# A change to a kernel

A Trainium2 kernel in Tile for eight cores. Each change is traced through the code before it is run; then its result is given, and at the end why.

## The inputs

From the reference program:

~~~python
kernel_name = 'mk_adaln_ffn_d1_seqx_r8_eb8bde'
~~~

The reference program's inputs, by name, type and shape, before any split over the cores:

~~~text
x: bfloat16 [128, 32, 256]
cond_2048: bfloat16 [128, 256]
L0_cond_W_ih: bfloat16 [256, 768]
L0_cond_W_hh: bfloat16 [256, 768]
L0_cond_b_ih: bfloat16 [768]
L0_cond_b_hh: bfloat16 [768]
L0_ffn_w_gate_up: bfloat16 [2048, 256]
L0_ffn_w_proj: bfloat16 [256, 1024]
~~~

## The kernel

This version passes the check below. Lines that stand in the diff are not repeated here, as marked.

~~~python
import concourse.bass as bass
import concourse.tile as tile
from concourse import mybir
F32 = mybir.dt.float32
BF = mybir.dt.bfloat16
ACTF = mybir.ActivationFunctionType
# ... lines 7 to 12 stand in the diff
        "x": (CORES, None, None),
        "cond_2048": (CORES, None),
        "L0_ffn_w_gate_up": (CORES, None),
        "L0_ffn_w_proj": (None, CORES),
    }
def kernel(tc, ins, outs):
    nc = tc.nc
    x, cond = ins["x"], ins["cond_2048"]
    w_ih, w_hh = ins["L0_cond_W_ih"], ins["L0_cond_W_hh"]
    b_ih, b_hh = ins["L0_cond_b_ih"], ins["L0_cond_b_hh"]
    w_gu, w_pj = ins["L0_ffn_w_gate_up"], ins["L0_ffn_w_proj"]
    out = outs[0]
# ... lines 25 to 68 stand in the diff
        )
        nc.sync.dma_start(
            out=wn[:, 8:12, :].rearrange("p (a g) e -> p a (g e)", a=2),
            in_=w_pj[:, :].rearrange("(a p) h -> p a h", p=128),
        )
        for c in range(1, 4):
            nc.sync.dma_start(out=xt[c][:], in_=xsrc(8 * c, 8))
        for i, (t0, n) in enumerate(groups):
            if n == 8:
                xtail[i] = xt[t0 // 8]
            else:
                xtail[i] = cp.tile([n * B, 256], BF, name=f"xtail{i}")
                nc.sync.dma_start(out=xtail[i][:], in_=xsrc(t0, n))
        nc.gpsimd.memset(ident[:], 0.0)
        nc.gpsimd.affine_select(
            out=ident[:], in_=ident[:], compare_op=ALU.not_equal, fill=1.0,
            base=0, pattern=[[-1, 128]], channel_multiplier=1,
# ... lines 86 to 95 stand in the diff
            base=-6, pattern=[[-1, 6]], channel_multiplier=1,
        )
        nc.gpsimd.affine_select(
# ... lines 99 to 119 stand in the diff
                replica_groups=group,
                shared_outs=[every[:]] + [r[:] for r in recv],
                sems=1 + len(groups),
# ... lines 123 to 200 stand in the diff
            live = [0]
# ... lines 202 to 329 stand in the diff
                w = wq[:].rearrange("p g e -> p (g e)")
                for k in range(2):
                    for a in range(2):
                        nc.tensor.transpose(p[:, k * 256 + a * 128 : k * 256 + a * 128 + 128],
# ... lines 334 to 426 stand in the diff
~~~

## The check

Each version is built for the chip and then run in the instruction-level simulator with its race detector on. The run must end, and the outputs must be finite and agree with the reference within bounds. A version can fail by a data race, a semaphore race, a deadlock, NaN or inf, wrong values, a read of memory that it has not written, or a refusal by the build. The simulator fills memory that was never written with NaN and refuses most reads of bytes that still belong to an earlier tile. Tile gives a tile its slot at its first write; tiles of one tag take their slots in the order in which the code first writes them, while other ready work may be reordered; a deadlock over slots is found when the kernel is built. The race detector takes semaphore waits and drains, with what follows from them, as order. Queue order serves between TensorE's matmuls and transposes, except in the row-tile case below; on another engine it does not order a compute instruction's write after an earlier compute instruction's read, whatever the distance. It also counts as data races, when nothing orders them, two engines on one PSUM bank and 32-partition quadrant, reads included; two matmuls from different row tiles of one tiling mode into one bank and quadrant; and two Pool instructions in which different Q7 cores both read or both write the same 16 partitions, the cores being counted from each operand's start partition. A wait on an engine's compute instruction covers its earlier compute instructions. Most reads of SBUF or PSUM bytes last written under another tensor's name are refused, padding included.

## Change 1, to the kernel above

~~~diff
--- before.py
+++ after.py
@@ -7,6 +7,7 @@
 ALU = mybir.AluOpType
 ET = mybir.EngineType
 B, T, D, H = 16, 32, 256, 1024
+EPS = 1.1920928955078125e-07
 CORES = ("core_a", "core_b", "hbm")
 def input_shard_spec():
     return {
@@ -25,44 +26,57 @@
     group = [list(range(8))]
     with (
         tc.sbuf_pool(name="const", bufs=1) as cp,
-        tc.sbuf_pool(name="work", bufs=3) as wp,
-        tc.psum_pool(name="psum", bufs=2) as pp,
+        tc.sbuf_pool(name="work", bufs=4) as wp,
+        tc.psum_pool(name="ring", bufs=1) as rp,
+        tc.psum_pool(name="psum", bufs=6) as pp,
     ):
         ident = cp.tile([128, 128], BF, name="ident")
         xt = [cp.tile([128, 256], BF, name=f"xt{c}") for c in range(4)]
-        xtail = {}
-        wih = cp.tile([128, 2, 768], BF, name="wih")
-        whh = cp.tile([128, 2, 768], BF, name="whh")
+        wih_rn = cp.tile([128, 2, 2, 256], BF, name="wih_rn")
+        wih_z = cp.tile([128, 2, 256], BF, name="wih_z")
+        whh_rn = cp.tile([128, 2, 2, 256], BF, name="whh_rn")
+        whh_z = cp.tile([128, 2, 256], BF, name="whh_z")
+        whv = cp.tile([128, 2, 2, 256], BF, name="whv")
         ct = cp.tile([B, 256], BF, name="ct")
         bias = cp.tile([12, 128], BF, name="bias")
         wn = cp.tile([128, 12, 64], BF, name="wn")
-        x2 = [cp.tile([128, 2, 128], BF, name=f"x2_{c}") for c in range(4)]
-        x4 = [cp.tile([128, 2, 128], BF, name=f"x4_{c}") for c in range(4)]
+        x2 = cp.tile([128, 2, T * B], BF, name="x2")
+        x4 = cp.tile([128, 2, T * B], BF, name="x4")
         hT = cp.tile([128, 2, T * B], BF, name="hT")
         h0 = cp.tile([128, 2, B], BF, name="h0")
         H0 = cp.tile([128, 2, B], BF, name="H0")
         wsend = cp.tile([128, 768], BF, name="wsend")
         every = cp.tile([128, 8, 768], BF, name="every")
-        tr = [cp.tile([128, 2, B, 2], F32, name=f"tr{i}") for i in range(2)]
         selz = cp.tile([12, 6], BF, name="selz")
         sel4 = cp.tile([12, 6], BF, name="sel4")
-        selR = cp.tile([12, 2, B], BF, name="selR")
-        selZ = cp.tile([12, 2, B], BF, name="selZ")
+        selRZ = cp.tile([12, 2, 2, B], BF, name="selRZ")
         selN = cp.tile([12, 2, B, 2], BF, name="selN")
+        tRZ = cp.tile([128, 2, 2, B], F32, name="tRZ")
+        tN = cp.tile([128, 2, B, 2], F32, name="tN")
+        tr = [cp.tile([128, 2, B, 2], F32, name=f"tr{i}") for i in range(2)]
         ones = cp.tile([128, 1], BF, name="ones")
         mhalf = cp.tile([128, 1], F32, name="mhalf")
         warm = cp.tile([128, 8], F32, name="warm")
         pieces = [(4 * i, 4, 4) for i in range(7)] + [(28, 2, 8), (30, 1, 8), (31, 1, 4)]
         groups = [(0, 8), (8, 8), (16, 8), (24, 6), (30, 2)]
         recv = [cp.tile([128, n, 256], BF, name=f"recv{i}") for i, (_, n) in enumerate(groups)]
+        xtail = {}
+        RZ = rp.tile([128, 8, 2, 2, B], F32, name="RZ")
+        Nb = rp.tile([128, 8, 2, B, 2], F32, name="Nb")
         def xsrc(t0, n):
             return x[:, t0 : t0 + n, :].rearrange("b t d -> t b d")
-        nc.sync.dma_start(out=xt[0][:], in_=xsrc(0, 8))
-        nc.scalar.dma_start(out=bias[0:6, :], in_=b_ih[:].rearrange("(m p) -> m p", p=128))
-        nc.scalar.dma_start(out=bias[6:12, :], in_=b_hh[:].rearrange("(m p) -> m p", p=128))
-        nc.sync.dma_start(out=wih[:], in_=w_ih[:, :].rearrange("(k p) n -> p k n", p=128))
+        def w_rn(w):
+            return w[:, :].rearrange("(k p) (g n) -> p k g n", p=128, g=3)[:, :, 0:3:2, :]
+        def w_z(w):
+            return w[:, 256:512].rearrange("(k p) n -> p k n", p=128)
+        nc.gpsimd.dma_start(out=bias[0:6, :], in_=b_ih[:].rearrange("(m p) -> m p", p=128))
+        nc.gpsimd.dma_start(out=bias[6:12, :], in_=b_hh[:].rearrange("(m p) -> m p", p=128))
+        nc.sync.dma_start(out=wih_rn[:], in_=w_rn(w_ih))
+        nc.scalar.dma_start(out=xt[0][:], in_=xsrc(0, 8))
         nc.scalar.dma_start(out=ct[:], in_=cond[:, :])
-        nc.sync.dma_start(out=whh[:], in_=w_hh[:, :].rearrange("(k p) n -> p k n", p=128))
+        nc.sync.dma_start(out=whh_rn[:], in_=w_rn(w_hh))
+        nc.sync.dma_start(out=wih_z[:], in_=w_z(w_ih))
+        nc.scalar.dma_start(out=whh_z[:], in_=w_z(w_hh))
         nc.sync.dma_start(
             out=wn[:, 0:8, :].rearrange("p (a g) e -> p a (g e)", a=2),
             in_=w_gu[:, :].rearrange("(a p) d -> p a d", p=128),
@@ -86,10 +100,10 @@
         )
         nc.vector.memset(warm[:], 0.0)
         nc.scalar.activation(out=warm[:], in_=warm[:], func=ACTF.Silu)
+        nc.vector.memset(ones[:], 1.0 / H)
+        nc.vector.memset(mhalf[:], -0.5)
         for i in range(2):
             nc.vector.memset(tr[i][:], 0.0)
-        nc.vector.memset(ones[:], 1.0)
-        nc.vector.memset(mhalf[:], -0.5)
         nc.gpsimd.memset(selz[:], 0.0)
         nc.gpsimd.affine_select(
             out=selz[:], in_=selz[:], compare_op=ALU.not_equal, fill=2.0,
@@ -99,21 +113,18 @@
             out=sel4[:], in_=selz[:], compare_op=ALU.not_equal, fill=4.0,
             base=0, pattern=[[-1, 6]], channel_multiplier=1,
         )
-        nc.gpsimd.tensor_copy(
+        nc.vector.tensor_copy(
             out=selN[:, :, :, 0], in_=selz[:, 4:6].unsqueeze(2).to_broadcast([12, 2, B])
         )
-        nc.gpsimd.tensor_copy(
+        nc.vector.tensor_copy(
             out=selN[:, :, :, 1], in_=sel4[:, 4:6].unsqueeze(2).to_broadcast([12, 2, B])
         )
         nc.gpsimd.affine_select(
-            out=selz[:], in_=selz[:], compare_op=ALU.not_equal, fill=2.0,
+            out=sel4[:], in_=selz[:], compare_op=ALU.not_equal, fill=2.0,
             base=0, pattern=[[-1, 6]], channel_multiplier=1,
         )
-        nc.gpsimd.tensor_copy(
-            out=selR[:], in_=selz[:, 0:2].unsqueeze(2).to_broadcast([12, 2, B])
-        )
-        nc.gpsimd.tensor_copy(
-            out=selZ[:], in_=selz[:, 2:4].unsqueeze(2).to_broadcast([12, 2, B])
+        nc.vector.tensor_copy(
+            out=selRZ[:].rearrange("p g m b -> p (g m) b"), in_=sel4[:, 0:4].unsqueeze(2).to_broadcast([12, 4, B])
         )
         with (
             tc.collective(
@@ -123,78 +134,50 @@
             ) as cc,
             tc.manual_schedule(engines={ET.PE, ET.Activation, ET.DVE, ET.Pool}),
         ):
-            mm = nc.tensor.matmul
+            def mm(o, lhsT, rhs, start=False):
+                nc.tensor.matmul(o, lhsT=lhsT, rhs=rhs, start=start, stop=False, skip_group_check=True)
+            pe_q, gi_q, act_q, dve_q, pool_q = [], [], [], [], []
             def x_transpose(c):
                 p = pp.tile([128, 2, 128], BF, name="g")
                 for k in range(2):
                     nc.tensor.transpose(p[:, k, :], xt[c][:, k * 128 : (k + 1) * 128], ident[:])
                 return p
-            def x_copy(c, p):
-                if c:
-                    nc.scalar.mul(out=x2[c][:], in_=p[:], mul=2.0)
-                else:
-                    nc.vector.tensor_scalar_mul(x2[c][:], p[:], 2.0)
-                nc.vector.tensor_scalar_mul(x4[c][:], p[:], 4.0)
-            Rt, Zt, Nt = {}, {}, {}
-            def gi_items(c):
+            def gi(g, t0, n):
+                ts = slice(t0 * B, (t0 + n) * B)
                 items = []
-                def openR():
-                    Rt[c // 2] = pp.tile([128, 16, 2, B], F32, name="r")
-                    mm(Rt[c // 2][:], lhsT=bias[:], rhs=selR[:].unsqueeze(1).to_broadcast([12, 16, 2, B]),
-                       start=True, stop=False, skip_group_check=True)
-                def openZ():
-                    Zt[c // 2] = pp.tile([128, 16, 2, B], F32, name="z")
-                    mm(Zt[c // 2][:], lhsT=bias[:], rhs=selZ[:].unsqueeze(1).to_broadcast([12, 16, 2, B]),
-                       start=True, stop=False, skip_group_check=True)
-                def openN():
-                    Nt[c] = pp.tile([128, 8, 2, B, 2], F32, name="n")
-                    mm(Nt[c][:].rearrange("p t m b s -> p t (m b s)"), lhsT=bias[:],
-                       rhs=selN[:].rearrange("p m b s -> p (m b s)").unsqueeze(1).to_broadcast([12, 8, 64]),
-                       start=True, stop=False, skip_group_check=True)
-                ts = slice(8 * (c % 2), 8 * (c % 2) + 8)
-                def one(g, m, k):
-                    lhsT = wih[:, k, g * 256 + m * 128 : g * 256 + m * 128 + 128]
-                    if g == 2:
-                        mm(Nt[c][:, :, m, :, 1], lhsT=lhsT, rhs=x4[c][:, k, :].rearrange("p (t b) -> p t b", b=B),
-                           start=False, stop=False, skip_group_check=True)
-                    else:
-                        dst = (Rt if g == 0 else Zt)[c // 2]
-                        mm(dst[:, ts, m, :], lhsT=lhsT, rhs=x2[c][:, k, :].rearrange("p (t b) -> p t b", b=B),
-                           start=False, stop=False, skip_group_check=True)
-                if c % 2 == 0:
-                    items.append((512, openR))
                 for m in range(2):
                     for k in range(2):
-                        items.append((128, lambda m=m, k=k: one(0, m, k)))
-                items.append((512, openN))
+                        def one(m=m, k=k):
+                            src = (x4 if g == 2 else x2)[:, k, ts].rearrange("p (t b) -> p t b", b=B)
+                            if g == 0:
+                                mm(RZ[:, t0 % 8 : t0 % 8 + n, 0, m, :], wih_rn[:, k, 0, m * 128 : m * 128 + 128], src)
+                            elif g == 2:
+                                mm(Nb[:, t0 % 8 : t0 % 8 + n, m, :, 1], wih_rn[:, k, 1, m * 128 : m * 128 + 128], src)
+                            else:
+                                mm(RZ[:, t0 % 8 : t0 % 8 + n, 1, m, :], wih_z[:, k, m * 128 : m * 128 + 128], src)
+                        items.append((max(32, n * B), one))
+                return items
+            def refill(g, t0):
+                if g == 2:
+                    o = Nb[:, t0 % 8 : t0 % 8 + 4].rearrange("p t m b s -> p t (m b s)")
+                    i = tN[:].rearrange("p m b s -> p (m b s)")
+                else:
+                    o = RZ[:, t0 % 8 : t0 % 8 + 4].rearrange("p t g m b -> p t (g m b)")
+                    i = tRZ[:].rearrange("p g m b -> p (g m b)")
+                nc.scalar.copy(o, i.unsqueeze(1).to_broadcast([128, 4, 64]))
+            def hr(t, w, v):
                 for m in range(2):
                     for k in range(2):
-                        items.append((128, lambda m=m, k=k: one(2, m, k)))
-                if c % 2 == 0:
-                    items.append((512, openZ))
+                        mm(RZ[:, t % 8, 0, m, :], w[:, k, 0, m * 128 : m * 128 + 128], v[:, k, :])
+            def hn(t, w, v):
                 for m in range(2):
                     for k in range(2):
-                        items.append((128, lambda m=m, k=k: one(1, m, k)))
-                return items
-            def wblk(g, m, k):
-                return whh[:, k, g * 256 + m * 128 : g * 256 + m * 128 + 128]
-            def hr(t, v):
-                for m in range(2):
-                    for k in range(2):
-                        mm(Rt[t // 16][:, t % 16, m, :], lhsT=wblk(0, m, k), rhs=v[:, k, :],
-                           start=False, stop=False, skip_group_check=True)
+                        mm(Nb[:, t % 8, m, :, :], w[:, k, 1, m * 128 : m * 128 + 128],
+                           v[:, k, :].unsqueeze(2).to_broadcast([128, B, 2]))
             def hz(t, v):
                 for m in range(2):
                     for k in range(2):
-                        mm(Zt[t // 16][:, t % 16, m, :], lhsT=wblk(1, m, k), rhs=v[:, k, :],
-                           start=False, stop=False, skip_group_check=True)
-            def hn(t, v):
-                for m in range(2):
-                    for k in range(2):
-                        mm(Nt[t // 8][:, t % 8, m, :, :], lhsT=wblk(2, m, k),
-                           rhs=v[:, k, :].unsqueeze(2).to_broadcast([128, B, 2]),
-                           start=False, stop=False, skip_group_check=True)
-            pe_q, gi_q, act_q, dve_q, pool_q = [], [], [], [], []
+                        mm(RZ[:, t % 8, 1, m, :], whh_z[:, k, m * 128 : m * 128 + 128], v[:, k, :])
             hm = [cp.tile([128, 8, n * B], BF, name=f"hm{i}") for i, (_, n) in enumerate(groups)]
             sq = [cp.tile([128, 8, n * B], BF, name=f"sq{i}") for i, (_, n) in enumerate(groups)]
             todo = [8 * n for _, n in groups]
@@ -202,128 +185,123 @@
             def unit(i, j0):
                 t0, n, nj = pieces[i]
                 nt = n * B
-                last = t0 == T - 1
                 gr = [q for q, (g0, gn) in enumerate(groups) if g0 <= t0 < g0 + gn][0]
                 off = (t0 - groups[gr][0]) * B
-                g = pp.tile([128, 2, nj, nt], F32, name="g")
-                first = True
-                for a in range(nj):
+                st = {}
+                def pe(a):
+                    if a == 0:
+                        st["g"] = pp.tile([128, 2, nj, nt], F32, name="g")
                     j = j0 + a
                     for s in range(2):
                         for k in range(2):
                             o = k * 256 + (j % 2) * 128
-                            rhs = Hlast[0][:, k, :] if last else hT[:, k, t0 * B : t0 * B + nt]
-                            mm(g[:, s, a, :], lhsT=every[:, 4 * s + j // 2, o : o + 128], rhs=rhs,
-                               start=first, stop=False, skip_group_check=True)
-                            first = False
+                            mm(st["g"][:, s, a, :], every[:, 4 * s + j // 2, o : o + 128], hT[:, k, t0 * B : t0 * B + nt],
+                               start=a == 0 and s == 0 and k == 0)
+                    if a == nj - 1:
+                        act_q.append((60 + nj * nt * 0.84, b))
                 def b():
                     sl = wp.tile([128, nj, nt], BF, name="sl")
-                    nc.scalar.activation(out=sl[:], in_=g[:, 0], func=ACTF.Silu, scale=0.5 if last else 1.0)
+                    nc.scalar.activation(out=sl[:], in_=st["g"][:, 0], func=ACTF.Silu, scale=0.5)
+                    hj = hm[gr][:, j0 : j0 + nj, off : off + nt]
                     def c():
-                        hj = hm[gr][:, j0 : j0 + nj, off : off + nt]
-                        if last:
-                            nc.vector.scalar_tensor_tensor(out=hj, in0=g[:, 1], scalar=0.5, in1=sl[:], op0=ALU.mult, op1=ALU.mult)
-                        else:
-                            nc.vector.tensor_mul(hj, sl[:], g[:, 1])
+                        nc.vector.tensor_mul(hj, sl[:], st["g"][:, 1])
                         live[0] -= 1
-                        def d():
-                            nc.gpsimd.tensor_mul(sq[gr][:, j0 : j0 + nj, off : off + nt], hj, hj)
-                            todo[gr] -= nj * n
-                            if gr == len(groups) - 1:
-                                if last:
-                                    pe_q.extend([(280, lambda j=j: proj(gr, j, 1), j == 0) for j in range(j0, j0 + nj)])
-                            elif todo[gr] == 0:
-                                pe_q[0:0] = [(280, lambda j=j: proj(gr, j, 1), j == 0) for j in range(8)]
-                        pool_q.append(d)
-                    dve_q.append((70 + nj * nt, c))
-                act_q.append(b)
+                    def d():
+                        nc.vector.tensor_mul(sq[gr][:, j0 : j0 + nj, off : off + nt], hj, hj)
+                        todo[gr] -= nj * n
+                        if todo[gr] == 0:
+                            pe_q[0:0] = [(288, lambda j=j: proj(gr, j), j == 0) for j in range(8)]
+                    dve_q.append((70 + nj * nt * 1.04, c))
+                    dve_q.append((70 + nj * nt * 0.52, d))
+                return [(4 * max(32, nt), lambda a=a: pe(a), a == 0) for a in range(nj)]
             po = {}
-            def proj(i, j0, nj):
+            def proj(i, j):
                 t0, n = groups[i]
                 nt = n * B
-                if j0 == 0:
+                if j == 0:
                     po[i] = pp.tile([128, 257], F32, name="g")
+                    for jj in range(8):
+                        mm(po[i][:nt, 256:257], sq[i][:, jj, :], ones[:], start=jj == 0)
                 p = po[i]
-                for j in range(j0, j0 + nj):
-                    mm(p[:nt, 0:256], lhsT=hm[i][:, j, :], rhs=every[:, j, 512:768],
-                       start=j == 0, stop=False, skip_group_check=True)
-                    mm(p[:nt, 256:257], lhsT=sq[i][:, j, :], rhs=ones[:], start=False, stop=False, skip_group_check=True)
-                if j0 + nj == 8:
+                mm(p[:nt, 0:256], hm[i][:, j, :], every[:, j, 512:768])
+                if j == 0:
+                    ms = wp.tile([128, 1], F32, name="ms")
+                    inv = wp.tile([128, 1], F32, name="inv")
+                    ot = wp.tile([128, 256], BF, name="ot")
+                    st = {"f": f"{i}"}
                     def e():
-                        ms = wp.tile([128, 1], F32, name="ms")
-                        nc.vector.tensor_scalar(out=ms[:nt], in0=p[:nt, 256:257], scalar1=1.0 / H,
-                                                scalar2=1.1920928955078125e-07, op0=ALU.mult, op1=ALU.add)
-                        inv = wp.tile([128, 1], F32, name="inv")
-                        def pw():
-                            nc.gpsimd.tensor_tensor(out=inv[:nt], in0=ms[:nt], in1=mhalf[:nt], op=ALU.pow)
-                            ot = wp.tile([128, 256], BF, name="ot")
-                            def f(h):
-                                cs = slice(128 * h, 128 * h + 128)
-                                nc.vector.scalar_tensor_tensor(out=ot[:nt, cs], in0=p[:nt, cs], scalar=inv[:nt],
-                                                               in1=xtail[i][:nt, cs], op0=ALU.mult, op1=ALU.add)
-                                if h:
-                                    live[0] -= 1
-                                    pool_q.append(lambda: send(i, ot))
-                            dve_q.append((260, lambda: f(0)))
-                            dve_q.append((260, lambda: f(1)))
-                        pool_q.append(pw)
+                        nc.vector.tensor_scalar_add(ms[:nt], p[:nt, 256:257], 4 * EPS)
+                        pool_q.append(lambda: nc.gpsimd.tensor_tensor(
+                            out=inv[:nt], in0=ms[:nt], in1=mhalf[:nt], op=ALU.pow))
+                    po[i, "v"] = (inv, ot)
                     dve_q.insert(0, (75, e))
+                if j == 7:
+                    inv, ot = po[i, "v"]
+                    def f(h):
+                        cs = slice(128 * h, 128 * h + 128)
+                        nc.vector.scalar_tensor_tensor(out=ot[:nt, cs], in0=p[:nt, cs], scalar=inv[:nt],
+                                                       in1=xtail[i][:nt, cs], op0=ALU.mult, op1=ALU.add)
+                        if h:
+                            live[0] -= 1
+                            pool_q.append(lambda: send(i, ot))
+                    dve_q.append((260, lambda: f(0)))
+                    dve_q.append((260, lambda: f(1)))
             def send(i, ot):
                 t0, n = groups[i]
                 nt = n * B
-                cc.remote_dma_broadcast_einops(recv[i][:], ot[:nt], remote_sem=cc.sems[1 + i], repeat="R (t b) f -> S (R b) t f", sizes={"t": n, "b": B})
+                cc.remote_dma_broadcast_einops(recv[i][:], ot[:nt], remote_sem=cc.sems[1 + i],
+                                               repeat="R (t b) f -> S (R b) t f", sizes={"t": n, "b": B})
                 cc.wait_inc(cc.sems[1 + i], 16, acquire=[recv[i][:]])
-                nc.sync.dma_start(
-                    out=out[:, t0 : t0 + n, :], in_=recv[i][:],
-                )
+                nc.sync.dma_start(out=out[:, t0 : t0 + n, :], in_=recv[i][:])
             def run_pe(budget):
                 while pe_q and budget > 0:
                     cost, f, need = pe_q[0]
-                    if need and live[0] >= 2:
+                    if need and live[0] >= 5:
                         break
                     pe_q.pop(0)
                     live[0] += need
                     f()
                     budget -= cost
-            def flush(q):
-                for _ in range(len(q)):
-                    q.pop(0)()
-            def flush_dve(budget):
-                while dve_q and budget > 0:
-                    cost, f = dve_q[0]
-                    if cost > budget:
-                        break
-                    dve_q.pop(0)
-                    f()
-                    budget -= cost
+            def flush(q, budget=None):
+                while q:
+                    if budget is not None:
+                        if q[0][0] > budget:
+                            break
+                        budget -= q[0][0]
+                        q.pop(0)[1]()
+                    else:
+                        q.pop(0)()
             asum = cp.tile([128, 12], F32, name="asum")
             sc = cp.tile([128, 12], BF, name="scl")
-            hf = cp.tile([128, 12], F32, name="hf")
+            hf = cp.tile([128, 2, 12], F32, name="hf")
             m1 = cp.tile([128, 12, 64], BF, name="m1")
             m2 = cp.tile([128, 12, 64], BF, name="m2")
             wq = cp.tile([128, 12, 64], BF, name="wq")
             qdone = []
             def quant_items():
+                qs = [slice(4 * i, 4 * i + 4) for i in range(3)]
+                def bc(v, q):
+                    return v[:, q].unsqueeze(2).to_broadcast([128, 4, 64])
                 def red(q):
                     nc.vector.tensor_reduce(out=asum[:, q], in_=wn[:, q], axis=mybir.AxisListType.X, op=ALU.add,
                                             apply_absolute_value=True)
                 def scales():
                     nc.vector.tensor_scalar(out=sc[:], in0=asum[:], scalar1=1.0 / 64, scalar2=1e-8, op0=ALU.mult, op1=ALU.max)
-                    nc.vector.tensor_scalar_mul(hf[:], sc[:], 0.5)
+                    nc.vector.tensor_scalar_mul(hf[:, 0], sc[:], 0.5)
+                    nc.vector.tensor_scalar_mul(hf[:, 1], sc[:], -0.5)
+                    for q in qs:
+                        pool_q.append(lambda q=q: nc.gpsimd.tensor_tensor(out=m2[:, q], in0=wn[:, q], in1=bc(hf[:, 1], q), op=ALU.is_lt))
                 def cmp1(q):
-                    nc.vector.tensor_tensor(out=m1[:, q], in0=wn[:, q], in1=hf[:, q].unsqueeze(2).to_broadcast([128, 4, 64]), op=ALU.is_gt)
-                def cmp2(q):
-                    nc.vector.scalar_tensor_tensor(out=m2[:, q], in0=wn[:, q], scalar=-1.0,
-                                                   in1=hf[:, q].unsqueeze(2).to_broadcast([128, 4, 64]), op0=ALU.mult, op1=ALU.is_gt)
+                    nc.vector.tensor_tensor(out=m1[:, q], in0=wn[:, q], in1=bc(hf[:, 0], q), op=ALU.is_gt)
+                def sub(q):
+                    nc.vector.tensor_sub(m1[:, q], m1[:, q], m2[:, q])
                     def pl():
-                        nc.gpsimd.tensor_tensor(out=m1[:, q], in0=m1[:, q], in1=m2[:, q], op=ALU.subtract)
-                        nc.gpsimd.tensor_tensor(out=wq[:, q], in0=m1[:, q], in1=sc[:, q].unsqueeze(2).to_broadcast([128, 4, 64]), op=ALU.mult)
+                        nc.gpsimd.tensor_tensor(out=wq[:, q], in0=m1[:, q], in1=bc(sc, q), op=ALU.mult)
                         qdone.append(q)
                     pool_q.append(pl)
-                qs = [slice(4 * i, 4 * i + 4) for i in range(3)]
-                its = [(330, lambda q=q: red(q)) for q in qs] + [(160, scales)]
-                for q in qs:
-                    its += [(330, lambda q=q: cmp1(q)), (330, lambda q=q: cmp2(q))]
+                its = [(330, lambda q=q: red(q)) for q in qs] + [(200, scales)]
+                its += [(330, lambda: cmp1(qs[0])), (330, lambda: cmp1(qs[1])), (200, lambda: sub(qs[0])),
+                        (330, lambda: cmp1(qs[2])), (200, lambda: sub(qs[1])), (200, lambda: sub(qs[2]))]
                 return its
             def quant_transpose():
                 p = pp.tile([128, 768], BF, name="g")
@@ -334,93 +312,110 @@
                                             w[:, a * 256 + k * 128 : a * 256 + k * 128 + 128], ident[:])
                 for a in range(2):
                     nc.tensor.transpose(p[:, 512 + a * 128 : 640 + a * 128], w[:, 512 + a * 128 : 640 + a * 128], ident[:])
-                def cp1():
-                    nc.scalar.copy(wsend[:, 0:384], p[:, 0:384])
-                    nc.scalar.copy(wsend[:, 384:768], p[:, 384:768])
-                act_q.append(cp1)
+                act_q.insert(0, (380, lambda: nc.scalar.copy(wsend[:, 384:768], p[:, 384:768])))
+                act_q.insert(0, (380, lambda: nc.scalar.copy(wsend[:, 0:384], p[:, 0:384])))
             def wgather():
                 cc.remote_dma_broadcast_einops(every[:], wsend[:], remote_sem=cc.sems[0], repeat="R p f -> S p R f")
                 cc.wait_inc(cc.sems[0], 16, acquire=[every[:]])
+            mm(RZ[:].rearrange("p t g m b -> p t (g m b)"), bias[:],
+               selRZ[:].rearrange("p g m b -> p (g m b)").unsqueeze(1).to_broadcast([12, 8, 64]), start=True)
+            mm(Nb[:].rearrange("p t m b s -> p t (m b s)"), bias[:],
+               selN[:].rearrange("p m b s -> p (m b s)").unsqueeze(1).to_broadcast([12, 8, 64]), start=True)
             p0 = x_transpose(0)
-            x_copy(0, p0)
+            nc.vector.tensor_scalar_mul(x2[:, :, 0:32], p0[:, :, 0:32], 2.0)
+            nc.vector.tensor_scalar_mul(x4[:, :, 0:32], p0[:, :, 0:32], 4.0)
             pc = pp.tile([128, 2, B], BF, name="g")
             for k in range(2):
                 nc.tensor.transpose(pc[:, k, :], ct[:, k * 128 : (k + 1) * 128], ident[:B, :B])
             nc.vector.tensor_scalar_mul(H0[:], pc[:], 2.0)
             nc.vector.tensor_copy(h0[:], pc[:])
-            first = gi_items(0)
-            for cost, f in sorted(first, key=lambda cf: -cf[0]):
+            nc.vector.tensor_scalar_mul(x2[:, :, 32:128], p0[:, :, 32:128], 2.0)
+            nc.vector.tensor_scalar_mul(x4[:, :, 32:128], p0[:, :, 32:128], 4.0)
+            for _, f in gi(0, 0, 2) + gi(2, 0, 2):
                 f()
+            nc.gpsimd.tensor_scalar_mul(whv[:], whh_rn[:], 0.5)
             dve_q.extend(quant_items())
-            Hlast = [None]
             wt, queued = None, set()
             h_prev = h0[:]
             u = v = None
+            ob = lambda t: Nb[:, t % 8].rearrange("p m b s -> p (m b s)")
             for t in range(T):
+                Rt, Nt, Zt = RZ[:, t % 8, 0], Nb[:, t % 8], RZ[:, t % 8, 1]
+                trt = tr[t % 2]
                 if t == 0:
-                    hr(0, H0)
-                    hn(0, H0)
+                    hr(0, whh_rn, H0)
+                    hn(0, whh_rn, H0)
+                    for _, f in gi(1, 0, 2):
+                        f()
                     hz(0, H0)
                 else:
-                    hr(t, u)
-                    hn(t, u)
+                    hr(t, whh_rn, u)
+                    hn(t, whh_rn, u)
                     hz(t, Hs)
-                nc.scalar.activation(out=tr[t % 2][:, :, :, 1], in_=Rt[t // 16][:, t % 16], func=ACTF.Tanh, scale=0.25)
+                nc.scalar.activation(out=trt[:, :, :, 1], in_=Rt, func=ACTF.Tanh, scale=0.25)
                 if t:
-                    flush_dve(470)
-                    flush(pool_q)
-                s = wp.tile([128, 64], F32, name="s")
+                    flush(dve_q, 480)
                 nc.vector.tensor_tensor_scan(
-                    out=s[:], data0=tr[t % 2][:].rearrange("p m b s -> p (m b s)"),
-                    data1=Nt[t // 8][:, t % 8].rearrange("p m b s -> p (m b s)"),
-                    initial=0.0, op0=ALU.mult, op1=ALU.add)
+                    out=Nt.rearrange("p m b s -> p (m b s)"), data0=trt[:].rearrange("p m b s -> p (m b s)"),
+                    data1=Nt.rearrange("p m b s -> p (m b s)"), initial=0.0, op0=ALU.mult, op1=ALU.add)
                 tz = wp.tile([128, 2, B], F32, name="tz")
-                nc.scalar.activation(out=tz[:], in_=Zt[t // 16][:, t % 16], func=ACTF.Tanh, scale=0.25)
+                nc.scalar.activation(out=tz[:], in_=Zt, func=ACTF.Tanh, scale=0.25)
                 v = wp.tile([128, 2, B], BF, name="v")
                 nc.vector.scalar_tensor_tensor(out=v[:], in0=tz[:], scalar=1.0, in1=h_prev, op0=ALU.add, op1=ALU.mult)
-                n_ = wp.tile([128, 2, B], F32, name="n_")
-                nc.scalar.activation(
-                    out=n_[:], in_=s[:].rearrange("p (m b s) -> p m b s", m=2, s=2)[:, :, :, 1], func=ACTF.Tanh, scale=0.25)
+                if t:
+                    flush(dve_q, 210)
+                nc.scalar.activation(out=Nt[:, :, :, 1], in_=Nt[:, :, :, 1], func=ACTF.Tanh, scale=0.25)
                 u = wp.tile([128, 2, B], BF, name="u")
-                nc.vector.scalar_tensor_tensor(out=u[:], in0=tz[:], scalar=1.0, in1=n_[:], op0=ALU.subtract, op1=ALU.mult,
-                                               reverse0=True)
+                nc.vector.scalar_tensor_tensor(out=u[:], in0=tz[:], scalar=1.0, in1=Nt[:, :, :, 1], op0=ALU.subtract,
+                                               op1=ALU.mult, reverse0=True)
+                Hs = hT[:, :, t * B : (t + 1) * B]
+                nc.vector.scalar_tensor_tensor(out=Hs, in0=v[:], scalar=1.0 if t == 0 else 0.5, in1=u[:],
+                                               op0=ALU.mult, op1=ALU.add)
+                if t == 0:
+                    for _, f in gi(0, 2, 6) + gi(2, 2, 6) + gi(1, 2, 6):
+                        f()
+                    pt = pp.tile([128, 128], F32, name="g")
+                    mm(pt[:, 0:64], bias[:], selN[:].rearrange("p m b s -> p (m b s)"), start=True)
+                    mm(pt[:, 64:128], bias[:], selRZ[:].rearrange("p g m b -> p (g m b)"))
+                    act_q.append((160, lambda: nc.scalar.copy(tN[:].rearrange("p m b s -> p (m b s)"), pt[:, 0:64])))
+                    act_q.append((160, lambda: nc.scalar.copy(tRZ[:].rearrange("p g m b -> p (g m b)"), pt[:, 64:128])))
                 if 1 <= t <= 3:
-                    x_copy(t, x_transpose(t))
-                if t % 8 == 2 and t + 8 < T:
-                    gi_q.extend(gi_items(t // 8 + 1))
+                    p = x_transpose(t)
+                    cs = slice(t * 128, t * 128 + 128)
+                    act_q.append((300, lambda cs=cs, p=p: nc.scalar.mul(out=x2[:, :, cs], in_=p[:], mul=2.0)))
+                    act_q.append((300, lambda cs=cs, p=p: nc.scalar.mul(out=x4[:, :, cs], in_=p[:], mul=4.0)))
+                if t % 4 == 3 and 8 <= t + 5 < T:
+                    n0 = t + 5
+                    act_q.insert(0, (310, lambda n0=n0: (refill(2, n0), gi_q.extend(gi(2, n0, 4)))))
+                    act_q.insert(0, (310, lambda n0=n0: (refill(0, n0), gi_q.extend(gi(0, n0, 4) + gi(1, n0, 4)))))
                 if len(qdone) == 3 and wt is None:
                     wt = t
                     quant_transpose()
+                if wt is not None and t == wt + 1:
                     pool_q.append(wgather)
                 for i, (t0, n, nj) in enumerate(pieces):
-                    if i not in queued and t >= t0 + n and wt is not None and t >= wt + 3:
+                    if i not in queued and t >= t0 + n and wt is not None and t >= wt + 5:
                         queued.add(i)
                         for j0 in range(0, 8, nj):
-                            pe_q.append((4 * nj * max(32, n * B), lambda i=i, j0=j0: unit(i, j0), True))
-                quota = -(-len(gi_q) // max(1, 7 - t % 8))
+                            pe_q.extend(unit(i, j0))
                 spent = 0
-                for _ in range(quota):
+                while gi_q and spent < 300:
                     cost, f = gi_q.pop(0)
                     f()
                     spent += cost
-                run_pe(1200 - spent)
-                flush(act_q)
+                run_pe((1000 if wt is None or t < wt + 8 else 1300) - spent)
+                flush(act_q, 620)
+                flush(pool_q)
                 if t + 1 < T:
-                    hr(t + 1, v)
-                    hn(t + 1, v)
-                Hs = wp.tile([128, 2, B], BF, name="Hs")
-                nc.vector.tensor_add(Hs[:], u[:], v[:])
-                if t + 1 < T:
-                    hdst = hT[:, :, t * B : (t + 1) * B]
-                    nc.gpsimd.tensor_scalar_mul(hdst, Hs[:], 0.5)
-                    h_prev = hdst
-            Hlast[0] = Hs
-            i = len(pieces) - 1
-            assert len(queued) == i
-            for j0 in range(0, 8, pieces[i][2]):
-                pe_q.append((0, lambda i=i, j0=j0: unit(i, j0), True))
+                    hr(t + 1, whh_rn if t == 0 else whv, v)
+                    hn(t + 1, whh_rn if t == 0 else whv, v)
+                h_prev = Hs
+            for i, (t0, n, nj) in enumerate(pieces):
+                if i not in queued:
+                    for j0 in range(0, 8, nj):
+                        pe_q.extend(unit(i, j0))
             while pe_q or act_q or dve_q or pool_q:
-                run_pe(600)
-                flush(act_q)
-                flush_dve(99999)
+                run_pe(1100)
+                flush(act_q, 1e9)
+                flush(dve_q, 1e9)
                 flush(pool_q)
~~~

### Trace

1. The diff, in order.
- `EPS` added.
- Pools: `work` bufs 4; PSUM `ring` (tags RZ, Nb, bufs 1) and `psum` (tag `g` only, bufs 6).
- Weights are split into `wih_rn/_z` and `whh_rn/_z`, with `whv` added; x2, x4 become single tiles; selRZ, tRZ, tN are new; the loads move between queues.
- `ones` becomes 1/H; selN and selRZ are copied on VectorE, with sel4 rewritten.
- `gi`, `refill`, `hr/hn/hz` use a ring of 8 timesteps.
- `unit` is split per `a`; `proj` sums sq at j==0; `e` and `f` are queued separately.
- `run_pe` limit is 5; `flush` gains budgets.
- Quantisation uses `is_lt` on Pool; wsend copies and wgather are split over steps.
- In the step, hT holds 2h, and the scan and tanh work in place in PSUM.
- The tail loop drains four queues.

2. PSUM space. RZ is 8*2*2*16*4 = 2048 bytes, Nb the same, one bank each. Tag `g` peaks at 2*4*64*4 = 2048 bytes, so six banks. The total is 8, which fits exactly.

3. Does the ring keep accumulation right? One start matmul covers all 512 columns of RZ, one covers Nb, and no later start goes there. The bits stay set, and per the Trainium skill's PSUM page ScalarE writes do not change them, so later matmuls add to what `refill` wrote. At t=3 slots 0..3 are refilled after step 3 used slot 3; 12 gi items of 64 follow, 5+5+2 in t=4..6, before slot 0 is used for step 8. The last refill is at t=23 (n0=28), done by t=26. In time.

4. Scales. At t=0, Hs = v+u = 2h. Later v = (1+tz)*2h and Hs = 0.5v+u = 2h; `whv` halves v's weights from t=1. Gate scale 0.5, hm doubled, mean of 4hm² plus 4*EPS, inv halved: consistent. In `proj` the start on column 256 clears the bank's bits, so j=0 overwrites columns 0:256.

5. New operands. The scan has SBUF data0 and PSUM data1, fp32 out; u has one PSUM input; Pool ops touch SBUF only. All legal.

6. Can `wgather` run before both wsend copies? DVE queue with budgets 480 and 210: red at t=1,2,3, scales at t=3 (second flush), cmp1(0) t=4, cmp1(1) and sub0 t=5, cmp1(2) and sub1 t=6, sub2 t=7. So qdone reaches 3 at the end of t=7 and wt=8. Act budget 620: one 380 copy at t=8, the other at t=9; wgather is flushed at t=9 after it. Ordered.

7. Is `inv` written before `f` reads it? The write is queued by `e`: `pool_q.append(lambda: nc.gpsimd.tensor_tensor(out=inv[:nt], ...op=ALU.pow))`. `f` is queued in dve_q at j==7. The pow is issued only at `flush(pool_q)`. A j-item costs 288, and eight never fit one run_pe. In the main loop e runs in the DVE flush of the next step and pow at that step's end, so f follows. The tail begins with `run_pe(1100)`, before any DVE flush. If j0 runs at t=31, then e is still queued when j7 is reached. Does a group start at t=31?

8. Unit costs for pieces 0..6: PE 4×256, b 275, c 336, d 203; f 260 each. DVE does one c+d per step (336 in 480, then 203 in 210); two f's take two steps, since 220 is left after the first. Units u1..u6 are queued at t=13, u7,u8 at 16, u9,u10 at 20, u11,u12 at 24, u13,u14 at 28.
- PE t=13: 680, u1 a0-2. t=14: 872, u1a3, u2a0-2; b1. t=15: 1000, u2a3, u3a0-2; act spends 620 on refills, b2 waits. t=16: 980, u3a3, u4a0-2; b2,b3. t=17: u4a3, u5a0-2; b4. t=18: 1172, u5a3, u6; b5,b6.
- DVE: u1 at 15, nothing at 16, u2 at 17, u3 at 18, u4 at 19. Group 0 closes at 19; its j0-4 run (1300), e at 20.

9. Middle trips.
- t=20: e, u5; j5-7, then u7a0; dve_q is c6 d6 f f. t=21: u6; b7 follows the f's. t=22, t=23: one f each. t=23 act is refills only; b9,b10 wait.
- t=24: u7; u11 issued; b9,b10. t=25: u8, closing group 1; PE 980 gives j0-3; b11. t=26: e, u9; PE 1172 gives j4-7 and u12a0; the f's stand behind c10 d10 c11 d11. t=27: u10; u12 completes, b12. t=28: u11; u13, u14a0-1. t=29, t=30: one f each; u14, then u15 complete.
- `live` never exceeds 4 here, so no j0 is held.

10. Last trip, t=31. The first flush runs c12 (336 of 480), the second d12 (203.12 of 210). Group 2 is pieces 4 and 5, u9..u12: `todo[2]` becomes 0 and eight proj items go to the front. live is 3. run_pe has 1300 with gi_q empty: j0 to j4 (1012, 724, 436, 148, -140). j0 puts e of group 2 at the front of dve_q. No DVE flush follows in this step.

11. First tail round. `run_pe(1100)`: j5 (812), j6 (524), j7 (236); j7 appends both f's. Then `flush(dve_q, 1e9)` runs e, which writes ms and only appends pow to pool_q, then c13..d15, then f(0) and f(1) with `scalar=inv[:nt]`. `flush(pool_q)` comes after. So f reads `inv` of group 2, a fresh `wp.tile`, before any write is issued; the pow write comes later in program order. Tile can only order that as a write after a read, so nothing makes f wait for it.

12. Slots of `g`: live stays within 5 and each earlier release is issued before the next first write; xt copies drain by t=4. No slot cycle appears before the finding.

13. Forecast: the ring, scales and gather hold. The fault is f's read of group 2's `inv`, fixed by issue order and so met on every schedule: a read of a tile that nothing has written. The builder may report it itself; as NaN it would show in the output. The read of unwritten memory comes first.

Verdict before the run: it reads memory that it has not written, or goes out of bounds (chance of passing: 5 in 100).

### Result

The version was refused by the build.

~~~text
AssertionError: tensor_tensor on nc.gpsimd: is_lt with in0 dt.bfloat16, in1 dt.float32 and out dt.bfloat16 has no Pool-engine datapath: with a floating-point out the Pool engine runs only pow, or add, subtract and mult on floating-point inputs (neuron-cc: NCC_IBIR766 "the Pool engine only supports pow/add/subtract/mult for float TensorTensor", or NCC_IXCG966 / NCC_IXCG083 when in0 is a 32- or 64-bit integer); use nc.vector.tensor_tensor
~~~

## Trying a fix

The build refuses `is_lt` on Pool for in0 `wn` (bfloat16), in1 `hf[:, 1]` (float32) and out `m2` (bfloat16): with a floating-point out, a `tensor_tensor` on Pool runs only pow, add, subtract and mult. The line is the lambda that `scales()` appends to `pool_q`; the change put it there in place of VectorE's `cmp2`. Step 5 checked only that Pool stays in SBUF. The repair needs the compare on VectorE before the first `sub`. Swapping the engine inside the lambda keeps its place at the end of t=3, before `cmp1(qs[0])` at t=4, so no queue count moves. The other printed Pool tensor_tensor ops are pow and mult, both allowed. Behind this stands the fault of steps 7, 10 and 11: in the tail `e` only queues the pow, while both `f` items read `inv` in that same VectorE flush. Issuing the pow inside `e` puts the write first.

~~~diff
--- before.py
+++ after.py
@@ -232,6 +232,5 @@
                     def e():
                         nc.vector.tensor_scalar_add(ms[:nt], p[:nt, 256:257], 4 * EPS)
-                        pool_q.append(lambda: nc.gpsimd.tensor_tensor(
-                            out=inv[:nt], in0=ms[:nt], in1=mhalf[:nt], op=ALU.pow))
+                        nc.gpsimd.tensor_tensor(out=inv[:nt], in0=ms[:nt], in1=mhalf[:nt], op=ALU.pow)
                     po[i, "v"] = (inv, ot)
                     dve_q.insert(0, (75, e))
@@ -291,5 +290,5 @@
                     nc.vector.tensor_scalar_mul(hf[:, 1], sc[:], -0.5)
                     for q in qs:
-                        pool_q.append(lambda q=q: nc.gpsimd.tensor_tensor(out=m2[:, q], in0=wn[:, q], in1=bc(hf[:, 1], q), op=ALU.is_lt))
+                        pool_q.append(lambda q=q: nc.vector.tensor_tensor(out=m2[:, q], in0=wn[:, q], in1=bc(hf[:, 1], q), op=ALU.is_lt))
                 def cmp1(q):
                     nc.vector.tensor_tensor(out=m1[:, q], in0=wn[:, q], in1=bc(hf[:, 0], q), op=ALU.is_gt)
~~~

VectorE already takes the same dtypes with `is_gt`, so `is_lt` should build. The compares keep their place in the issue order, so `wt` stays 8 and the counts of steps 6 to 12 hold. `e` enters `dve_q` before either `f`, so with the pow inside it `inv` is always written first. No tile or slot is added. The remaining risk is a fault of the large change that neither the build message nor the trace has shown. Chance of passing: 77 in 100.

The patched version was refused by the build.

~~~text
ValueError: Unable to balance aps with more than 3 dims for APs wih_rn_111 and L0_cond_W_ih with shapes [128, 4, 1, 256] and [128, 2, 2, 256]; aps [[1024, 128], [256, 4], [1, 1], [1, 256]] and [[768, 128], [98304, 2], [512, 2], [1, 256]]
Generated at kernel.py:74
ant_traceback:   File "test.py", line 546, in test_kernel
_ret = kernel(tc, ins, outs)
File "kernel.py", line 74, in kernel
nc.sync.dma_start(out=wih_rn[:], in_=w_rn(w_ih))
I-146:  SP DMACopy out=[sym_ap(wih_rn_111)] in=[sym_ap(L0_cond_W_ih)] queue=qSPDynamicHW mode=Copy oob_is_err=True cce_op=AluOpType.bypass single_packet=False ant_dge_precooked=False  update:S[DMAHW1_88]+=16 layer=timed_kernel
~~~

### A second try, on top of the first

The run shows the first fault gone: the `is_lt` message has not returned, and another refusal now shows. Whether the `inv` cure holds is not yet tested. The message names `nc.sync.dma_start(out=wih_rn[:], in_=w_rn(w_ih))`: its two patterns cannot be balanced within 3 dims. The change's `w_rn` takes gates 0 and 2 of three. Its source steps 768 over 128 partitions, 98304 (128 rows of 768) over k, 512 over the gate and 1 over 256 columns: four dims, none of which merge. The old load of all 768 columns needed three. `whh_rn` is loaded through the same `w_rn` and would be refused next. A repair has to drop one dim per transfer. One DMA per k leaves partition, gate and column, and keeps both tiles, their layout and every reader. The `w_z` loads already have three dims.

~~~diff
--- before.py
+++ after.py
@@ -66,14 +66,16 @@
         def xsrc(t0, n):
             return x[:, t0 : t0 + n, :].rearrange("b t d -> t b d")
-        def w_rn(w):
-            return w[:, :].rearrange("(k p) (g n) -> p k g n", p=128, g=3)[:, :, 0:3:2, :]
+        def w_rn(w, k):
+            return w[k * 128 : (k + 1) * 128, :].rearrange("p (g n) -> p g n", g=3)[:, 0:3:2, :]
         def w_z(w):
             return w[:, 256:512].rearrange("(k p) n -> p k n", p=128)
         nc.gpsimd.dma_start(out=bias[0:6, :], in_=b_ih[:].rearrange("(m p) -> m p", p=128))
         nc.gpsimd.dma_start(out=bias[6:12, :], in_=b_hh[:].rearrange("(m p) -> m p", p=128))
-        nc.sync.dma_start(out=wih_rn[:], in_=w_rn(w_ih))
+        for k in range(2):
+            nc.sync.dma_start(out=wih_rn[:, k], in_=w_rn(w_ih, k))
         nc.scalar.dma_start(out=xt[0][:], in_=xsrc(0, 8))
         nc.scalar.dma_start(out=ct[:], in_=cond[:, :])
-        nc.sync.dma_start(out=whh_rn[:], in_=w_rn(w_hh))
+        for k in range(2):
+            nc.sync.dma_start(out=whh_rn[:, k], in_=w_rn(w_hh, k))
         nc.sync.dma_start(out=wih_z[:], in_=w_z(w_ih))
         nc.scalar.dma_start(out=whh_z[:], in_=w_z(w_hh))
~~~

Each source is now [128, 2, 256] with steps 768, 512 and 1. Its destination is 512 adjacent elements per partition, which splits into the same three dims. The two k halves fill the same bytes as before, and Tile orders each reader after the load of the bytes that it reads. Two more DMAs are issued and no memory is added. The risk lies in the rest of the change, which has not yet been simulated: the tail order, the in-place PSUM work and the slots of tag `g`. Chance of passing: 77 in 100.

The patched version passed the check.

The run confirms that the patched version builds and passes; it was not run on a chip. Together the patches cure both refusals. The pow moved into `e` has its write-before-read order from the code, but no run tested that hunk alone. Given up are the compares on Pool beside VectorE, and one DMA per `_rn` tile. The loads could also be split per gate, which leaves three dims too.

## Why change 1 failed

Two build rules decide the case, and both come from the messages: the Pool engine's short list of operations for a floating-point out, and the limit on dims when the two sides of a DMA are balanced. Before the change the compares stood on `nc.vector`, and each weight load took all columns of its matrix, so no gate dim was left over.

The tail read of `inv` is a third matter, which the trace found and no run reached. Tile orders accesses by the order in which the code issues them, so a write issued after a read cannot feed it. The old `pw` issued the pow and only then appended both `f` items to `dve_q`. That nesting protected `inv` until the change queued `f` apart from the pow.

On a chip. The build refuses this version, so no program exists and nothing reaches a chip.

The trace in hindsight. Step 5 went wrong: "Pool ops touch SBUF only. All legal." It tested memory access and never took the Pool calls one by one for operation and dtype. The hunk of `scales` prints engine, operation and tiles together, and it moves onto Pool a compare that stood on `nc.vector`. With the Pool operation list in hand, that decides the case.

Step 1 lists the split weights, and no later step counts the dims of their DMAs. `[:, :, 0:3:2, :]` after `p k g n` shows four in one line.

Step 6 walked through the quantisation schedule and counted only time. Step 13's "The read of unwritten memory comes first" is false, because the build raised before any read could be judged.

Steps 7, 10 and 11 describe a hazard that was not run on its own. The patched version removed it before any simulation, so its pass does not show that the hazard would have been reported.

To carry over. When a change puts an elementwise operation on Pool, check that exact operation with its input and output dtypes against what the build accepts on Pool. SBUF placement alone does not make it legal. When a change gives a DMA another access pattern, such as one that skips part of a row, count the dims on both sides that do not merge; four were refused here, and three were accepted.
